# A change to a kernel

A Trainium2 kernel in raw Bass. Each change is traced through the code before it is run; then its result is given, and at the end why.

## The inputs

From the reference program:

~~~python
kernel_name = 'mk_flamingo_gated_d2_seqx_r4_c89df9'
~~~

The reference program's inputs, by name, type and shape:

~~~text
x: float32 [8, 112, 512]
ctx_512: float32 [8, 375, 128]
g_xattn: float32 [2]
g_ffn: float32 [2]
L0_xattn_Wq: float32 [2048, 512]
L0_xattn_w_kc_q: float32 [16, 128, 384]
L0_xattn_w_kc_kv: float32 [16, 128, 128]
L0_xattn_W_qr: float32 [16, 384, 64]
L0_xattn_W_kr: float32 [16, 128, 64]
L0_xattn_Wo: float32 [512, 2048]
L0_ffn_w1: float32 [2048, 512]
L0_ffn_b1: float32 [2048]
L0_ffn_w2: float32 [512, 2048]
L0_ffn_b2: float32 [512]
L1_xattn_Wq: float32 [2048, 512]
L1_xattn_w_kc_q: float32 [16, 128, 384]
L1_xattn_w_kc_kv: float32 [16, 128, 128]
L1_xattn_W_qr: float32 [16, 384, 64]
L1_xattn_W_kr: float32 [16, 128, 64]
L1_xattn_Wo: float32 [512, 2048]
L1_ffn_W0: float32 [2048, 512]
L1_ffn_bias0: float32 [2048]
L1_ffn_W1: float32 [512, 2048]
L1_ffn_bias1: float32 [512]
~~~

## The kernel

This version passes the check below. Parts that the changes do not touch are left out, as marked.

~~~python
from contextlib import ExitStack
import concourse.bass as bass
from concourse import mybir
ALU = mybir.AluOpType
ACT = mybir.ActivationFunctionType
AX_X = mybir.AxisListType.X
F32 = mybir.dt.float32
F16 = mybir.dt.float16
BF16 = mybir.dt.bfloat16
ds = bass.ds
P = 128
B, S, D = 8, 112, 512
L, DC = 375, 128
H, K, DCQ, R = 16, 128, 384, 64
F = 2048
T = B * S
NT = T // P
HALF = T // 2
LC, LP = 3, L // 3
LPAD = L + 1
DK = D // P
QK = DCQ // P
FK = F // P
PAIRS = H // 2
ABS_W = 512
N_ABS = 2 * D * F // (P * ABS_W)
WC = 4
W_SCALE = 64.0
M_SCALE = 1024.0
P_SCALE = 2.0 ** 14
KV_SCALE = 64.0
MAGIC = 1.5 * 2.0 ** 23
EPS = 1e-5
TURN, SCORES, EXPS, NORM = ("T",), ("X",), ("E",), ("N",)
def ropes(u, *blocks):
    return [("B", u, j) for j in blocks]
TENSOR = ([
# ... lines 38 to 55 left out
SCALAR = ([
# ... lines 57 to 74 left out
VECTOR = ([
# ... lines 76 to 93 left out
GPSIMD = ([
# ... lines 95 to 106 left out
MARKS = ("X", "T", "E", "N", "H", "L", "V")
SPLIT_KINDS = ("A", "C", "U", "M", "Q", "R")
def flamingo(nc, x_d, out_d, w, tab):
    with ExitStack() as ctx:
        def sb(name, shape, dt):
            return ctx.enter_context(nc.sbuf_tensor(name, shape, dt))
        def sem(name):
            return ctx.enter_context(nc.semaphore(name))
# ... lines 115 to 130 left out
        rinv = sb("rinv", [P, 2, 2], F32)
        SCRATCH = 17152
        arena = sb("arena", [P, 22528], F32)
        scratch = sb("scratch", [P, SCRATCH], F32)
# ... lines 135 to 195 left out
        ps = ctx.enter_context(nc.psum_tensor("ps", [P, 8, 512], F32))
# ... lines 197 to 208 left out
        s_gate = sem("gates_done")
        def load_pair(sp, layer, q, free=None):
            order = ("qr", "kcq", "wq") if layer == 1 or free is not None else ("wq", "kcq", "qr")
            for n in order + ("kckv", "wo"):
# ... lines 213 to 229 left out
            def __init__(self, tag):
                self.stat = sem(f"{tag}_stats")
                self.moments = sem(f"{tag}_moments")
                self.var = sem(f"{tag}_var_eps")
                self.rstd = sem(f"{tag}_rstd")
                self.normed = sem(f"{tag}_normed")
                self.turned = sem(f"{tag}_transposed")
                self.high = sem(f"{tag}_high")
                self.low = sem(f"{tag}_low")
# ... lines 239 to 242 left out
        def norm_stats(dve, m, t, x):
            nc.vector.bn_stats(n_st[:, t, :], x[:, t, :]).then_inc(m.stat, 1)
            dve.wait_ge(m.stat, t + 1)
            nc.vector.bn_aggr(n_mv[:, t, :], n_st[:, t, :]).then_inc(m.moments, 1)
            dve.wait_ge(m.moments, t + 1)
            nc.vector.tensor_scalar(n_ve[:, t:t + 1], n_mv[:, t, 1:2], EPS, None,
                                    ALU.add).then_inc(m.var, 1)
        def norm_rstd(pool, m, t):
            pool.wait_ge(m.var, t + 1)
            nc.gpsimd.tensor_tensor(n_rstd[:, t:t + 1], n_ve[:, t:t + 1], half_neg[:, 0:1],
                                    ALU.pow).then_inc(m.rstd, 1)
        def norm_apply(dve, m, t, x):
            dve.wait_ge(m.rstd, t + 1)
            if t >= 2:
                dve.wait_ge(m.turned, t - 1)
            nc.vector.tensor_scalar(xn_sb[:, t % 2, :], x[:, t, :], n_mv[:, t, 0:1],
                                    n_rstd[:, t:t + 1], ALU.subtract,
                                    ALU.mult).then_inc(m.normed, 1)
        def norm_turn(pe, m, t, bank, free, banks=1):
            pe.wait_ge(m.normed, t + 1)
            if t >= banks:
                pe.wait_ge(free, t + 1 - banks)
            for c in range(DK):
                last = nc.tensor.transpose(ps[:, bank, c * P:(c + 1) * P],
                                           xn_sb[:, t % 2, c * P:(c + 1) * P], eye)
            last.then_inc(m.turned, 1)
        def norm_high(act, m, t, bank):
            act.wait_ge(m.turned, t + 1)
            nc.scalar.activation(xnT[:, 0, :, t * P:(t + 1) * P],
                                 ps[:, bank, :].rearrange("p (c n) -> p c n", c=DK),
                                 ACT.Copy).then_inc(m.high, 1)
        def norm_low(dve, m, t, bank):
            dve.wait_ge(m.high, t + 1)
            nc.vector.tensor_tensor(xnT[:, 1, :, t * P:(t + 1) * P],
                                    ps[:, bank, :].rearrange("p (c n) -> p c n", c=DK),
                                    xnT[:, 0, :, t * P:(t + 1) * P],
                                    ALU.subtract).then_inc(m.low, 1)
        n0 = Norm("n0")
        s_const = sem("constants_made")
# ... lines 282 to 288 left out
        KV_ROWS = ((0, 112), (112, LP))
        def start_sync(sp):
            sp.dma_start(x_first[:, 0:3], xt_d[:, 0:3]).then_inc(s_x[0], 16)
            sp.dma_start(ident[:, :], tab["ident"]).then_inc(s_ident, 16)
            sp.dma_start(x_first[:, 3:NT], xt_d[:, 3:NT]).then_inc(s_x[1], 16)
            load_pair(sp, 0, 0)
# ... lines 295 to 307 left out
        def start_gpsimd(pool):
# ... lines 309 to 325 left out
            for b in range(0, B, 2):
                nc.gpsimd.tensor_tensor(kvn[0:LP, b:b + 2], kvn[0:LP, b:b + 2],
                                        kvt[0:LP, b:b + 2], ALU.add).then_inc(kv_roped, 1)
        def start_vector(dve):
            dve.wait_ge(s_x[0], 16)
# ... lines 331 to 344 left out
        def start_tensor(pe):
            pe.wait_ge(s_ident, 16)
            for t in range(NT):
                norm_turn(pe, n0, t, 6 + t % 2, n0.low, banks=2)
        def kv_turn(pe, b):
            pe.wait_ge(n0.low, NT)
            pe.wait_ge(kv_roped, b // 2 + 1)
            if b >= 2:
                pe.wait_ge(kv_low, b - 1)
            for c in range(LC):
                last = nc.tensor.transpose(ps[:, 6 + b % 2, c * LP:(c + 1) * LP],
                                           kvn[0:LP, b, c, :], ident[0:LP, 0:LP])
            last.then_inc(kv_turned, 1)
        def kv_halves(act, b):
            act.wait_ge(kv_turned, b + 1)
            nc.scalar.activation(kvT[:, 0, b * L:(b + 1) * L], ps[:, 6 + b % 2, 0:L],
                                 ACT.Copy).then_inc(kv_high, 1)
        def kvn_high(act, b):
            act.wait_ge(kv_roped, b // 2 + 1)
            nc.scalar.activation(kvn_hi[0:LP, b:b + 2], kvn[0:LP, b:b + 2], ACT.Copy,
                                 scale=KV_SCALE).then_inc(kvn_halved, 1)
        def kvn_low(dve, b):
            dve.wait_ge(kvn_halved, b // 2 + 1)
            nc.vector.scalar_tensor_tensor(
                kvn_lo[0:LP, b:b + 2].rearrange("p b c d -> p (b c d)"),
                kvn[0:LP, b:b + 2].rearrange("p b c d -> p (b c d)"), KV_SCALE,
                kvn_hi[0:LP, b:b + 2].rearrange("p b c d -> p (b c d)"),
                ALU.mult, ALU.subtract).then_inc(kvn_split, 1)
        def kv_lows(dve, b):
            dve.wait_ge(kv_high, b + 1)
            nc.vector.tensor_tensor(kvT[:, 1, b * L:(b + 1) * L], ps[:, 6 + b % 2, 0:L],
                                    kvT[:, 0, b * L:(b + 1) * L],
                                    ALU.subtract).then_inc(kv_low, 1)
        asum = stat[:, 216:248]
        w_absed = sem("ternary_weights_abs")
        abs_loaded = [sem(f"ternary_part_loaded{i}") for i in range(2)]
        def attention(layer):
            groups = [g for slot in TENSOR[layer] for g in slot if g[0] not in MARKS]
            order = [g for g in groups if g[0] not in ("S", "K")]
            NG = len(order)
            at = {g: i for i, g in enumerate(order)}
            bank_of = {g: 2 + i % 4 for i, g in enumerate(groups)}
            N_THIS = at["C" if layer == 0 else "Q", 1] + 1
# ... lines 388 to 390 left out
            NS = len(split_order)
# ... lines 392 to 417 left out
            def nth(q, per, k):
                return q * per + k + 1
            def nth_group(q, g):
                return nth(q, NG, at[g]) + (NG if g in this else 0)
            def nth_split(q, g):
                return nth(q, NS, split_at[g]) + (NS if g in this else 0)
            def batch(p, s, back):
                return (p, s - back) if s >= back else (p - 1, s - back + B)
            def is_batch(p):
                return not isinstance(p, int) or 0 <= p < PAIRS
            def first(p):
                return isinstance(p, int) and p < 0
            kv_behind = {5: (0, 1), 6: (2, 3, 4), 7: (5, 6, 7)}
            def runs(p, g):
                if g[0] == "S":
                    return is_batch(batch(p, g[1], 3)[0])
                return is_batch(pair_of(p, g))
            def pair_of(p, g):
                return p if g in this or (g[0] == "K" and g[1] >= 2) else p + 1
            def bank(p, g):
                return ps[:, bank_of[g], :]
            def sums_ps(s):
                return bank(0, ("S", s))[:, 0:2 * S].rearrange("p (h n) -> p h n", h=2)
# ... lines 441 to 462 left out
            def pieces(p, g):
                kind, n = g[0], g[1]
                src = bank(p, g)
                if kind == "A":
                    return src[:, 0:HALF], qhk_hi[:, n % 2, :], qhk_lo[:, n % 2, :], 1.0 / W_SCALE
                if kind in ("C", "Q"):
                    half = slice(n * B // 2, (n + 1) * B // 2)
                    return (src[:, 0:HALF].rearrange("p (b n) -> p b n", b=B // 2),
                            qr_hi[:, half, 0:S], qr_lo[:, half, 0:S], c_scale)
                if kind == "R":
                    return src[:, 0:2 * R], wkr_hi, wkr_lo, W_SCALE
                return src, mq_hi, mq_lo, M_SCALE
            with nc.Block() as block:
# ... lines 476 to 480 left out
                        def free(n):
                            if n == "qr":
                                sp.wait_ge(group_done, nth_group(q - 1, ("R", 0)))
                            elif n in ("kckv", "wo"):
                                sp.wait_ge(group_done, nth_group(q - 1, last_u))
                            elif layer == 0:
                                sp.wait_ge(split_lo, nth(q - 1, 2, 0 if n == "wq" else 1))
                            else:
                                sp.wait_ge(group_done,
                                           nth_group(q - 1, ("M" if n == "wq" else "W", 0)))
                        load_pair(sp, layer, q, free)
                @block.tensor
                def _(pe):
# ... lines 494 to 507 left out
                    def keys(p, g):
                        q, b = pair_of(p, g), g[1]
                        wait_bank(pe, p, g)
                        pe.wait_ge(group_out, nth_group(q, ("R", 0)))
                        if layer == 0 and first(p):
                            pe.wait_ge(kv_low, b + 1)
                        for i, (v, j) in enumerate(((wkr_hi, 0), (wkr_hi, 1), (wkr_lo, 0))):
                            last = nc.tensor.matmul(bank(p, g)[:, 0:L], v,
                                                    kvT[:, j, b * L:(b + 1) * L],
                                                    start=(i == 0), stop=(i == 2))
                        last.then_inc(k_done, 1)
                    def turn(p, s):
                        pe.wait_ge(prob_done, nth(p, B, s))
                        pe.wait_ge(turn_out, nth(p, B, s))
                        for c in range(LC):
                            for hh in range(2):
                                last = nc.tensor.transpose(
                                    turn_ps[0:LP, c, hh * S:(hh + 1) * S],
                                    prob[0:S, s % 2, hh, c * LP:(c + 1) * LP], ident[0:S, 0:S])
                        last.then_inc(turn_done, 1)
                    def weigh(it, slot):
                        p, s = batch(it, slot, 3)
                        pe.wait_ge(turn_out, nth(p, B, s) + 1)
                        if layer == 0 and isinstance(p, int) and p == 0:
                            pe.wait_ge(kvn_split, s // 2 + 1)
                        wait_bank(pe, it, ("S", slot))
                        for c in range(LC):
                            cols = slice(c * 2 * S, (c + 1) * 2 * S)
                            for i, (kv, pr) in enumerate(((kvn_hi, probT_hi), (kvn_hi, probT_lo),
                                                          (kvn_lo, probT_hi))):
                                last = nc.tensor.matmul(bank(it, ("S", slot))[:, 0:2 * S],
                                                        kv[0:LP, s, c, :],
                                                        pr[0:LP, s % 2, cols],
                                                        start=(c == 0 and i == 0),
                                                        stop=(c == LC - 1 and i == 2))
                        last.then_inc(sum_done, 1)
                    def three(out, lhs, rhs, chunks):
                        n = 0
                        for c in range(chunks):
                            for i, j in ((0, 0), (0, 1), (1, 0)):
                                last = nc.tensor.matmul(out, lhs[i](c), rhs[j](c), start=(n == 0),
                                                        stop=(n == 3 * chunks - 1))
                                n += 1
                        return last
                    def group(p, g):
# ... lines 553 to 556 left out
                        if kind == "K":
                            keys(p, g)
                            return
                        q, hh = pair_of(p, g), n % 2
                        out = bank(p, g)
                        wait_bank(pe, p, g)
                        if layer == 0 and first(p) and g == ("A", 0):
                            pe.wait_ge(n0.low, (HALF + P - 1) // P)
                        if kind == "A":
                            pe.wait_ge(split_lo, nth(q, 2, 0))
                            cols = slice((n // 2) * HALF, (n // 2 + 1) * HALF)
                            last = three(out[:, 0:HALF],
                                         [lambda c, v=v: v[:, c, hh * K:(hh + 1) * K]
                                          for v in (wq_hi, wq_lo)],
                                         [lambda c, i=i: xnT[:, i, c, cols] for i in range(2)], DK)
# ... lines 572 to 578 left out
                        if kind == "B":
# ... lines 580 to 582 left out
                            last = three(out[:, 0:HALF],
                                         [lambda c, v=v: v[:, hh, j * P:(j + 1) * P]
                                          for v in (kcq_hi, kcq_lo)],
                                         [lambda c, v=v: v[:, n % 2, :]
# ... lines 587 to 605 left out
                        if kind == "U":
                            pe.wait_ge(raw["kckv"], nth(q, 1, 0) * 16)
                            pe.wait_ge(raw["wo"], nth(q, 1, 0) * 16)
                            last = nc.tensor.matmul(out, raw_kckv[:, hh, :], raw_wo[:, hh, :],
                                                    start=True, stop=True)
                        if kind == "W":
# ... lines 612 to 632 left out
                    def iteration(p, slots=range(B)):
                        for s in slots:
                            for g in TENSOR[layer][s]:
                                if g[0] == "X":
                                    if is_batch(p):
                                        scores(p, s)
                                elif g[0] == "T":
                                    if is_batch(batch(p, s, 2)[0]):
                                        turn(*batch(p, s, 2))
                                elif g[0] not in MARKS and runs(p, g):
                                    group(p, g)
                            if layer == 0 and first(p):
                                for b in kv_behind.get(s, ()):
                                    kv_turn(pe, b)
                    if layer == 0:
                        start_tensor(pe)
                    pe.sem_inc(group_done, N_THIS)
                    pe.sem_inc(turn_done, 2)
                    pe.sem_inc(sum_done, 2)
                    iteration(-1)
                    pe.wait_ge(group_out, NG)
                    if layer == 0:
                        pe.wait_ge(kv_low, B)
                    iteration(0)
                    with pe.Fori(1, PAIRS - 1) as p:
                        iteration(p)
                    iteration(PAIRS - 1)
                    iteration(PAIRS, range(3))
                @block.scalar
                def _(act):
                    def exps(p, s):
                        act.wait_ge(max_done, nth(p, B, s))
                        act.wait_ge(turn_done, nth(p, B, s))
                        for hh in range(2):
                            last = nc.scalar.activation(
                                prob[0:S, s % 2, hh, :], scores_ps[0:S, hh, 0:L], ACT.Exp,
                                bias=mxn[0:S, s % 2, hh:hh + 1],
                                accum_out=rsum[0:S, s % 2, hh:hh + 1])
                        last.then_inc(exp_done, 1)
                    def turned_out(p, s):
                        act.wait_ge(turn_done, nth(p, B, s) + 2)
                        act.wait_ge(sum_done, nth(p, B, s))
                        nc.scalar.activation(
                            probT_hi[0:LP, s % 2, :].rearrange("p (c n) -> p c n", c=LC),
                            turn_ps[0:LP, :, 0:2 * S], ACT.Copy,
                            scale=P_SCALE).then_inc(turn_high, 1)
                    def sums_high(p, s, slot):
                        act.wait_ge(sum_done, nth(p, B, s) + 2)
                        nc.scalar.activation(ctx_hi[:, ds(2 * p, 2), s * S:(s + 1) * S],
                                             sums_ps(slot), ACT.Copy,
                                             scale=1.0 / (P_SCALE * KV_SCALE)).then_inc(sum_high, 1)
                    def keys_out(p, g):
                        q, b = pair_of(p, g), g[1]
                        act.wait_ge(k_done, nth(q, B, b))
                        if not (first(p) or (isinstance(q, int) and q == 0 and b < 2)):
                            act.wait_ge(k_ready, nth(q, B, b - 2))
                        nc.scalar.activation(kr[:, b % 2, 0:L], bank(p, g)[:, 0:L], ACT.Copy,
                                             scale=1.0 / W_SCALE).then_inc(k_out, 1)
                    def group_hi(p, g):
                        if g[0] == "S":
                            sums_high(*batch(p, g[1], 3), g[1])
                        if g[0] == "K":
                            keys_out(p, g)
                        if g[0] not in SPLIT_KINDS:
                            return
                        q = pair_of(p, g)
                        act.wait_ge(group_done, nth_group(q, g))
                        if g[0] == "U":
                            nc.scalar.activation(u_hi[:, ds(2 * q + g[1], 1), :],
                                                 bank(p, g)[:, None, :], ACT.Copy,
                                                 scale=W_SCALE).then_inc(group_high, 1)
                        else:
                            src, hi, _, scale = pieces(p, g)
                            nc.scalar.activation(hi, src, ACT.Copy, scale=scale)\
                                .then_inc(group_high, 1)
                    def weights_high(q, n):
                        name = ("wq", "kcq")[n]
                        act.wait_ge(raw[name], nth(q, 1, 0) * 16)
                        if not (isinstance(q, int) and q == 0):
                            act.wait_ge(group_done, nth_group(q - 1, (("A", 3), ("B", 3, 3))[n]))
                        if n == 0:
                            dst, src = wq_hi.rearrange("p c n -> p (c n)"), raw_wq
                        else:
                            dst, src = kcq_hi.rearrange("p c n -> p (c n)"), raw_kcq
                        nc.scalar.activation(dst, src, ACT.Copy,
                                             scale=W_SCALE).then_inc(split_hi, 1)
                    def iteration(p, slots=range(B)):
                        for s in slots:
                            for g in SCALAR[layer][s]:
                                if g[0] == "T":
                                    if is_batch(batch(p, s, 2)[0]):
                                        turned_out(*batch(p, s, 2))
                                elif g[0] == "E":
                                    if is_batch(p):
                                        exps(p, s)
                                elif g[0] == "H":
                                    if is_batch(p + 1):
                                        weights_high(p + 1, g[1])
                                elif g[0] == "V":
                                    if is_batch(p):
                                        absolute(p, g[1])
                                elif g[0] not in MARKS and runs(p, g):
                                    group_hi(p, g)
                            if layer == 0 and first(p):
                                for b in kv_behind.get(s, ()):
                                    kv_halves(act, b)
                                    if b % 2:
                                        kvn_high(act, b - 1)
                    def load_abs(p, i):
                        act.dma_start(wabs[:, i % 2:i % 2 + 1, :],
                                      w["w12"][ds(p, 1), :, i * ABS_W:(i + 1) * ABS_W]
                                      .rearrange("a p n -> p a n")).then_inc(abs_loaded[i % 2], 16)
                    def absolute(p, i):
                        if not (isinstance(p, int) and p == PAIRS - 1 and i == 3):
                            if not (isinstance(p, int) and p == 0 and i == 0):
                                act.wait_ge(w_absed, 4 * p + i)
                            load_abs(*((p, i + 1) if i < 3 else (p + 1, 0)))
                        act.wait_ge(abs_loaded[i % 2], 32 * p + 16 * (i // 2) + 16)
                        nc.scalar.activation(wabs[:, i % 2, :], wabs[:, i % 2, :], ACT.Abs,
                                             accum_out=asum[:, ds(4 * p + i, 1)])\
                            .then_inc(w_absed, 1)
# ... lines 754 to 767 left out
                def _(dve):
                    def maxima(p, s):
                        dve.wait_ge(scores_done, nth(p, B, s))
                        nc.vector.tensor_reduce(mxn[0:S, s % 2, :], scores_ps[0:S, :, 0:L],
                                                AX_X, ALU.max, negate=True).then_inc(max_done, 1)
                    def reciprocal(p, s):
                        dve.wait_ge(exp_done, nth(p, B, s) + 1)
                        nc.vector.reciprocal(rinv[0:S, s % 2, :],
                                             rsum[0:S, s % 2, :]).then_inc(recip_done, 1)
                    def sums_low(p, s, slot):
                        dve.wait_ge(sum_high, nth(p, B, s))
                        nc.vector.scalar_tensor_tensor(
                            ctx_lo[:, ds(2 * p, 2), s * S:(s + 1) * S], sums_ps(slot),
                            1.0 / (P_SCALE * KV_SCALE),
                            ctx_hi[:, ds(2 * p, 2), s * S:(s + 1) * S],
                            ALU.mult, ALU.subtract).then_inc(sum_out, 1)
                    def rope(p, q, g):
                        _, u, j = g
                        src = bank(p, g)[:, 0:HALF].rearrange("p (b n) -> p b n", b=B // 2)
                        for dst, t in (((roped[:, u % 2, 0], 0), (turned[:, 1], 4)),
                                       ((roped[:, u % 2, 1], 1), (turned[:, 0], 3)),
                                       ((roped[:, u % 2, 2], 2),),
                                       ((turned[:, 2], 5),))[j]:
                            last = nc.vector.tensor_tensor(
                                dst.rearrange("p (b n) -> p b n", b=B // 2), src,
                                ropeq[:, t:t + 1, :].to_broadcast([P, B // 2, S]), ALU.mult)
                        return last
                    def group_lo(p, g):
                        kind, n = g[0], g[1]
                        if kind == "S":
                            sums_low(*batch(p, n, 3), n)
                            return
                        if kind == "K":
                            return
                        q = pair_of(p, g)
                        if kind in SPLIT_KINDS:
                            dve.wait_ge(group_high, nth_split(q, g))
                            if kind == "U":
                                h = ds(2 * q + n, 1)
                                nc.vector.scalar_tensor_tensor(
                                    u_lo[:, h, :], bank(p, g)[:, None, :], W_SCALE, u_hi[:, h, :],
                                    ALU.mult, ALU.subtract).then_inc(group_out, 1)
                            else:
                                src, hi, lo, scale = pieces(p, g)
                                nc.vector.scalar_tensor_tensor(
                                    lo, src, scale, hi, ALU.mult,
                                    ALU.subtract).then_inc(group_out, 1)
                            return
                        dve.wait_ge(group_done, nth_group(q, g))
                        if kind == "G":
                            nc.vector.tensor_copy(wqr.rearrange("p c n -> p (c n)"),
                                                  bank(p, g)[:, 0:DCQ]).then_inc(group_out, 1)
                        if kind == "W":
                            nc.vector.tensor_copy(w_sb, bank(p, g)[:, 0:2 * R])\
                                .then_inc(group_out, 1)
                        if kind == "B":
                            if g[2] in (0, 3) and not (first(p) and n == 0):
                                dve.wait_ge(rope_add, nth(q, 8, 2 * (n - 1) + g[2] // 3))
                            rope(p, q, g).then_inc(group_out, 1)
                    def turned_low(p, s):
                        dve.wait_ge(turn_high, nth(p, B, s))
                        nc.vector.scalar_tensor_tensor(
                            probT_lo[0:LP, s % 2, :].rearrange("p (c n) -> p c n", c=LC),
                            turn_ps[0:LP, :, 0:2 * S], P_SCALE,
                            probT_hi[0:LP, s % 2, :].rearrange("p (c n) -> p c n", c=LC),
                            ALU.mult, ALU.subtract).then_inc(turn_out, 1)
                    def weights_low(q, n):
                        dve.wait_ge(split_hi, nth(q, 2, n))
                        hi, lo, src = ((wq_hi, wq_lo, raw_wq), (kcq_hi, kcq_lo, raw_kcq))[n]
                        nc.vector.scalar_tensor_tensor(
                            lo.rearrange("p c n -> p (c n)"), src, W_SCALE,
                            hi.rearrange("p c n -> p (c n)"), ALU.mult,
                            ALU.subtract).then_inc(split_lo, 1)
                    def iteration(p, slots=range(B)):
                        for s in slots:
                            for g in VECTOR[layer][s]:
                                if g[0] == "X":
                                    if is_batch(p):
                                        maxima(p, s)
                                elif g[0] == "T":
                                    if is_batch(batch(p, s, 2)[0]):
                                        turned_low(*batch(p, s, 2))
                                    if layer == 0 and isinstance(p, int) and p == 0 and s < B // 2:
                                        kvn_low(dve, 2 * s)
                                elif g[0] == "N":
                                    if is_batch(p):
                                        reciprocal(p, s)
                                elif g[0] == "L":
                                    if is_batch(p + 1):
                                        weights_low(p + 1, g[1])
                                elif g[0] not in MARKS and runs(p, g):
                                    group_lo(p, g)
                            if layer == 0 and first(p):
                                for b in kv_behind.get(s, ()):
                                    kv_lows(dve, b)
                    if layer == 0:
                        start_vector(dve)
                    dve.sem_inc(turn_out, 1)
                    dve.sem_inc(group_out, N_THIS)
                    iteration(-1)
                    iteration(0)
                    with dve.Fori(1, PAIRS - 1) as p:
                        iteration(p)
                    iteration(PAIRS - 1)
                    iteration(PAIRS, range(3))
                @block.gpsimd
                def _(pool):
                    def add(q, u, second):
                        pool.wait_ge(group_out, nth_group(q, ("B", u, 3 if second else 1)))
                        rows = slice(2, 3) if second else slice(0, 2)
                        nc.gpsimd.tensor_tensor(roped[:, u % 2, rows], roped[:, u % 2, rows],
                                                turned[:, rows], ALU.add).then_inc(rope_add, 1)
                    def keys_split(q, b):
                        pool.wait_ge(k_out, nth(q, B, b))
                        pool.sem_inc(taken, 1)
                        nc.gpsimd.tensor_copy(kr_hi[:, b % 2, 0:L], kr[:, b % 2, 0:L])\
                            .then_inc(k_high, 1)
                        pool.wait_ge(k_high, nth(q, B, b))
                        nc.gpsimd.tensor_tensor(kr_lo[:, b % 2, 0:L], kr[:, b % 2, 0:L],
                                                kr_hi[:, b % 2, 0:L],
                                                ALU.subtract).then_inc(k_ready, 1)
                    def normalise(p, s):
                        pool.wait_ge(recip_done, nth(p, B, s))
                        pool.sem_inc(taken, 1)
                        for hh in range(2):
                            last = nc.gpsimd.tensor_scalar(
                                prob[0:S, s % 2, hh, :], prob[0:S, s % 2, hh, :],
                                rinv[0:S, s % 2, hh:hh + 1], None, ALU.mult)
                        last.then_inc(prob_done, 1)
                    def iteration(p, slots=range(B)):
                        for s in slots:
                            for g in GPSIMD[layer][s]:
                                if g[0] == "N":
                                    if is_batch(p):
                                        normalise(p, s)
                                elif g[0] == "B" and runs(p, g):
                                    add(pair_of(p, g), g[1], g[2] == 3)
                                elif g[0] == "K" and runs(p, g):
                                    keys_split(pair_of(p, g), g[1])
                    if layer == 0:
                        start_gpsimd(pool)
                        pool.wait_ge(n0.turned, NT)
                    nc.gpsimd.memset(qr_hi[:, :, S:P], 0.0)
                    nc.gpsimd.memset(qr_lo[:, :, S:P], 0.0).then_inc(padded, 1)
                    iteration(-1)
                    iteration(0)
                    with pool.Fori(1, PAIRS - 1) as p:
                        iteration(p)
                    iteration(PAIRS - 1)
        f0_small = stat[:, 160:216].rearrange("p (a b) -> p a b", b=8)
        v1, r1, v2, r2, gs, m1, fac = [f0_small[:, i, 0:NT] for i in range(7)]
        nws = stat[:, 94:96]
        xq_early = xn_sb[:, :, :].rearrange("p a b -> p (a b)").bitcast(BF16)\
            .rearrange("p (t d) -> p t d", d=D)
        N_EARLY = 4
        f0_var = sem("f0_variances")
        f0_rstd1 = sem("f0_rstd1")
        f0_rstd2 = sem("f0_rstd2")
        xq_done = sem("f0_xq")
        def f0_rstd(pool, i, lo, hi):
            pool.wait_ge(f0_var, 2 * i + 1)
            nc.gpsimd.tensor_tensor(r1[:, lo:hi], v1[:, lo:hi], half_neg[:, lo:hi],
                                    ALU.pow).then_inc(f0_rstd1, 1)
            pool.wait_ge(f0_var, 2 * i + 2)
            nc.gpsimd.tensor_tensor(r2[:, lo:hi], v2[:, lo:hi], half_neg[:, lo:hi],
                                    ALU.pow).then_inc(f0_rstd2, 1)
        def f0_scales(dve, link, i, lo, hi):
            a, b, c, d, g, m_, f = [v[:, lo:hi] for v in (v1, r1, v2, r2, gs, m1, fac)]
            nc.vector.tensor_scalar(a, f0_mv[:, lo:hi, 1], EPS, None, ALU.add).then_inc(f0_var, 1)
            link(nc.vector.tensor_scalar(nws, wscale, -1.0 / 127.0, None, ALU.mult))
            dve.wait_ge(f0_rstd1, i + 1)
            link(nc.vector.tensor_tensor(c, b, b, ALU.mult))
            link(nc.vector.tensor_tensor(c, c, f0_mv[:, lo:hi, 1], ALU.mult))
            nc.vector.tensor_scalar(c, c, EPS, None, ALU.add).then_inc(f0_var, 1)
            dve.wait_ge(f0_rstd2, i + 1)
            link(nc.vector.tensor_tensor(d, b, d, ALU.mult))
            link(nc.vector.tensor_tensor(m_, f0_amax[:, lo:hi], d, ALU.mult))
            link(nc.vector.tensor_scalar(m_, m_, EPS, None, ALU.max))
            link(nc.vector.reciprocal(g, m_))
            link(nc.vector.scalar_tensor_tensor(g, g, 127.0, d, ALU.mult, ALU.mult))
            nc.vector.tensor_scalar(f, m_, nws[:, 0:1], None, ALU.mult)
        def f0_quantise(link, t, xq):
            link(nc.vector.tensor_scalar(xc[:, t, :], xc[:, t, :], gs[:, t:t + 1], MAGIC, ALU.mult,
                                         ALU.add))
            nc.vector.tensor_scalar(xq, xc[:, t, :], MAGIC, 127.0, ALU.subtract,
                                    ALU.min).then_inc(xq_done, 1)
        f0_mv = stat[:, 112:112 + 2 * NT].rearrange("p (t k) -> p t k", k=2)
        f0_amax = stat[:, 128:128 + NT]
        wscale = stat[:, 106:108]
        def out_projection(layer, x_from):
# ... lines 958 to 966 left out
            chain = sem(f"{tag}_chain")
            m = Norm(f"n{layer + 1}o") if layer == 1 else None
            asum2 = stat[:, 104:106]
            thr = stat[:, 108:110]
            nthr = stat[:, 110:112]
            with nc.Block() as block:
                @block.sync
                def _(sp):
                    sp.dma_start(x_sb, x_from).then_inc(x_in, 16)
                    if layer == 0:
                        for n in range(2 * WC):
                            if n >= 2:
                                sp.wait_ge(wused, n - 1)
                            sp.dma_start(wraw[:, n % 2, :], w["w12"][n]).then_inc(wload[n % 2], 16)
                    else:
                        for n in range(WC):
                            if n >= 2:
                                sp.wait_ge(wused, n - 1)
                            sp.dma_start(wraw[:, n % 2, :], w["W0"][n]).then_inc(wload[n % 2], 16)
                @block.tensor
                def _(pe):
                    def tile(t, b):
                        for h in range(H):
                            for i, (a, c) in enumerate(((ctx_hi, u_hi), (ctx_hi, u_lo),
                                                        (ctx_lo, u_hi))):
                                last = nc.tensor.matmul(ps[:, b, :], a[:, h, ds(t * P, P)],
                                                        c[:, h, :], start=(h == 0 and i == 0),
                                                        stop=(h == H - 1 and i == 2))
                        last.then_inc(done, 1)
# ... lines 996 to 1016 left out
                def _(pool):
                    if layer == 1:
                        for t in range(NT):
                            norm_rstd(pool, m, t)
                    else:
                        f0_rstd(pool, 0, 0, NT - 1)
                @block.vector
                def _(dve):
                    n_chain = [0]
                    def link(ins):
                        n_chain[0] += 1
                        ins.then_inc(chain, 1)
                        dve.wait_ge(chain, n_chain[0])
                    def add(t):
# ... lines 1031 to 1042 left out
                        link(nc.vector.tensor_scalar(xc[:, t, :], x_sb[:, t, :], f0_mv[:, t, 0:1],
                                                     None, ALU.subtract))
                        link(nc.vector.tensor_reduce(f0_amax[:, t:t + 1], xc[:, t, :], AX_X,
                                                     ALU.max, apply_absolute_value=True))
                    def ternary(n):
                        g, c = n // WC, n % WC
                        dve.wait_ge(wload[n % 2], 16 * (n // 2 + 1))
                        if n >= 1:
                            dve.wait_ge(wused, n)
                        nc.vector.tensor_scalar(junk[:, 0, :], wraw[:, n % 2, :], thr[:, g:g + 1],
                                                None, ALU.is_gt).then_inc(high, 1)
                        dve.wait_ge(high, n + 1)
                        nc.vector.scalar_tensor_tensor(wtern[g][:, c, :], wraw[:, n % 2, :],
                                                       nthr[:, g:g + 1], junk[:, 0, :], ALU.is_lt,
                                                       ALU.subtract).then_inc(wused, 1)
                    def low_half(c):
                        dve.wait_ge(high, c + 1)
                        nc.vector.scalar_tensor_tensor(wsplit_lo[:, c, :], wraw[:, c % 2, :],
                                                       W_SCALE, wsplit_hi[:, c, :], ALU.mult,
                                                       ALU.subtract).then_inc(wused, 1)
                    if layer == 0:
                        dve.wait_ge(w_absed, N_ABS)
# ... lines 1065 to 1089 left out
                def _(act):
                    if layer == 1:
                        for c in range(WC):
                            act.wait_ge(wload[c % 2], 16 * (c // 2 + 1))
                            nc.scalar.activation(wsplit_hi[:, c, :], wraw[:, c % 2, :], ACT.Copy,
                                                 scale=W_SCALE).then_inc(high, 1)
                        for t in range(NT):
                            norm_high(act, m, t, 4 + t % 2)
        def ffn0():
# ... lines 1099 to 1107 left out
            def xq(t):
                return xq_early[:, t, :] if t < N_EARLY else xq_late[:, t - N_EARLY, :]
            SUM, SQUARES, VEPS, RSTD, NMEAN, AMAX, MAXN, RECIP, QSCALE, FACTOR = range(10)
# ... lines 1111 to 1134 left out
            with nc.Block() as block:
                @block.sync
                def _(sp):
                    sp.dma_start(b1, w["b1"].to_broadcast([P, F])).then_inc(s_b1, 16)
                    sp.dma_start(b2, w["b2"].to_broadcast([P, D])).then_inc(s_b2, 16)
                    load_pair(sp, 1, 0)
                    for t in range(NT):
                        sp.wait_ge(xout, t + 1)
                        sp.dma_start(tab["x_mid"][:, t, :], x_sb[:, t, :]).then_inc(kept, 16)
                    sp.wait_ge(kept, 16 * NT)
# ... lines 1145 to 1151 left out
                    def quantise(t):
                        pool.wait_ge(h_var, t + 1)
                        nc.gpsimd.tensor_tensor(sc[:, t, RSTD:RSTD + 1], sc[:, t, VEPS:VEPS + 1],
                                                half_neg[:, 0:1], ALU.pow).then_inc(hrstd, 1)
                        pool.wait_ge(hscale, t + 1)
                        nc.gpsimd.tensor_scalar(h_sb[:, t % 3, :], h_sb[:, t % 3, :],
                                                sc[:, t, QSCALE:QSCALE + 1], MAGIC, ALU.mult,
                                                ALU.add).then_inc(shifted, 1)
# ... lines 1160 to 1168 left out
                def _(dve):
                    n_chain = [0]
                    def link(ins):
                        n_chain[0] += 1
                        ins.then_inc(chain, 1)
                        dve.wait_ge(chain, n_chain[0])
                    def front(t):
                        if t >= 3:
                            dve.wait_ge(hq_done, t - 2)
                        for n in range(4):
                            dve.wait_ge(up_done, 4 * t + n + 1)
                            nc.vector.scalar_tensor_tensor(
                                h_sb[:, t % 3, n * 512:(n + 1) * 512], ps[:, n, :],
                                fac[:, t:t + 1], b1[:, n * 512:(n + 1) * 512], ALU.mult,
                                ALU.add).then_inc(h_done, 1)
                    def mean(t):
                        s = sc[:, t, :]
                        dve.wait_ge(gelu_done, t + 1)
                        nc.vector.tensor_scalar(s[:, NMEAN:NMEAN + 1], s[:, SUM:SUM + 1], -1.0 / F,
                                                None, ALU.mult).then_inc(h_mean, 1)
                    def scale(t):
                        s = sc[:, t, :]
                        dve.wait_ge(squared, t + 1)
# ... lines 1192 to 1206 left out
                    def rounded(t):
                        dve.wait_ge(shifted, t + 1)
                        if t >= 2:
                            dve.wait_ge(hqT_ps, t - 1)
                        nc.vector.tensor_scalar(hq[:, t % 2, :], h_sb[:, t % 3, :], MAGIC, 127.0,
                                                ALU.subtract, ALU.min).then_inc(hq_done, 1)
                    def finish(t):
                        dve.wait_ge(down_done, t + 1)
                        dve.wait_ge(xb_done, t + 1)
                        nc.vector.scalar_tensor_tensor(x_sb[:, t, :], ps[:, 7, :],
                                                       sc[:, t, FACTOR:FACTOR + 1], x_sb[:, t, :],
                                                       ALU.mult, ALU.add).then_inc(xout, 1)
                        dve.wait_ge(xout, t + 1)
                        norm_stats(dve, m, t, x_sb)
# ... lines 1221 to 1242 left out
                    def turn_x(t):
                        pe.wait_ge(xq_done, t + 1)
                        if t >= 1:
                            pe.wait_ge(xqT_sb, t)
                        for c in range(DK):
                            at = 4 * 1024 + c * P
                            last = nc.tensor.transpose(psb[:, at:at + P],
                                                       xq(t)[:, c * P:(c + 1) * P], identb[:, :])
                        last.then_inc(xqT_ps, 1)
                    def up(t):
                        pe.wait_ge(xqT_sb, t + 1)
                        for n in range(4):
                            if t >= 1:
                                pe.wait_ge(h_done, 4 * t - 3 + n)
                            for c in range(DK):
                                last = nc.tensor.matmul(ps[:, n, :], xqT[:, t % 2, c, :],
                                                        wtern[0][:, c, n * 512:(n + 1) * 512],
                                                        start=(c == 0), stop=(c == DK - 1))
                            last.then_inc(up_done, 1)
                    def turn_h(t):
                        pe.wait_ge(hq_done, t + 1)
                        if t >= 1:
                            pe.wait_ge(hqT_sb, t)
                        for c in range(FK):
                            at = 5 * 1024 + c * P
                            last = nc.tensor.transpose(psb[:, at:at + P],
                                                       hq[:, t % 2, c * P:(c + 1) * P],
                                                       identb[:, :])
                        last.then_inc(hqT_ps, 1)
                    def down(t):
                        pe.wait_ge(hqT_sb, t + 1)
                        if t >= 1:
                            pe.wait_ge(xout, t)
                        for c in range(FK):
                            last = nc.tensor.matmul(ps[:, 7, :], hqT[:, t % 2, c, :],
                                                    wtern[1][:, c // 4,
                                                             (c % 4) * 512:(c % 4 + 1) * 512],
                                                    start=(c == 0), stop=(c == FK - 1))
                        last.then_inc(down_done, 1)
# ... lines 1282 to 1297 left out
                def _(act):
                    act.preload_act_table(ACT.Gelu)
                    def xqT_out(t):
                        act.wait_ge(xqT_ps, t + 1)
                        nc.scalar.activation(xqT[:, t % 2].rearrange("p c n -> p (c n)"),
                                             psb[:, 4 * 1024:4 * 1024 + D],
                                             ACT.Copy).then_inc(xqT_sb, 1)
                    xqT_out(0)
                    xqT_out(1)
                    for k in range(NT + 5):
# ... lines 1308 to 1325 left out
                        if 0 <= k - 2 < NT:
# ... lines 1327 to 1330 left out
                            nc.scalar.activation(hqT[:, t % 2].rearrange("p c n -> p (c n)"),
                                                 psb[:, 5 * 1024:5 * 1024 + F],
                                                 ACT.Copy).then_inc(hqT_sb, 1)
                        if 0 <= k - 5 < NT:
                            norm_high(act, m, k - 5, 4)
        def ffn1():
# ... lines 1337 to 1351 left out
            with nc.Block() as block:
                @block.sync
                def _(sp):
                    sp.dma_start(b1, w["bias1"].to_broadcast([P, D])).then_inc(b_loaded, 16)
                    for n in range(WC):
                        if n >= 2:
                            sp.wait_ge(w_used, n - 1)
                        sp.dma_start(wraw[:, n % 2, :], w["W1"][n]).then_inc(w_loaded[n % 2], 16)
                    for t in range(NT):
                        sp.wait_ge(x_done, t + 1)
                        sp.dma_start(out_t[:, t, :], x_sb[:, t, :]).then_inc(stored, 16)
                    sp.wait_ge(stored, 16 * NT)
                @block.tensor
                def _(pe):
                    def up(j, f, bank, n):
                        pe.wait_ge(gelu_done, n + 1)
                        for c in range(DK):
                            for i, v in enumerate((wsplit_hi, wsplit_lo)):
                                last = nc.tensor.matmul(ps[:, bank, 0:HALF],
                                                        v[:, c, ds(f * P, P)],
                                                        xnT[:, 0, c, j * HALF:(j + 1) * HALF],
                                                        start=(c == 0 and i == 0),
                                                        stop=(c == DK - 1 and i == 1))
                        last.then_inc(up_done, 1)
                    def down(t, bank):
                        pe.wait_ge(rounded, t + 1)
                        for c in range(FK):
                            cols = slice((c % 4) * 512, (c % 4 + 1) * 512)
                            for i, v in enumerate((w1_hi, w1_lo)):
                                last = nc.tensor.matmul(ps[:, bank, :], dT[:, c, ds(t * P, P)],
                                                        v[:, c // 4, cols],
                                                        start=(c == 0 and i == 0),
                                                        stop=(c == FK - 1 and i == 1))
                        last.then_inc(down_done, 1)
# ... lines 1386 to 1396 left out
                def _(act):
# ... lines 1398 to 1400 left out
                    def gelu(j, f, bank):
                        act.wait_ge(up_done, j * FK + f + 1)
                        nc.scalar.activation(dT[:, ds(f, 1), j * HALF:(j + 1) * HALF],
                                             ps[:, bank:bank + 1, 0:HALF], ACT.Gelu,
                                             bias=bias0[:, ds(f, 1)],
                                             scale=1.0 / W_SCALE).then_inc(gelu_done, 1)
                    with act.Fori(0, FK // 8) as g:
                        for i in range(8):
                            gelu(0, 8 * g + i, i % 4)
                            if i % 4 == 0:
                                act.wait_ge(w_loaded[i // 4], 16 * g + 16)
                                nc.scalar.activation(w1_hi[:, ds(2 * g + i // 4, 1), :],
                                                     wraw[:, i // 4:i // 4 + 1, :], ACT.Copy,
                                                     scale=W_SCALE).then_inc(high, 1)
                    with act.Fori(0, FK // 4) as g:
                        for i in range(4):
                            gelu(1, 4 * g + i, i)
                @block.vector
                def _(dve):
                    dve.sem_inc(rounded, 2)
                    for c in range(WC):
                        dve.wait_ge(high, c + 1)
                        nc.vector.scalar_tensor_tensor(w1_lo[:, c, :], wraw[:, c % 2, :], W_SCALE,
                                                       w1_hi[:, c, :], ALU.mult,
                                                       ALU.subtract).then_inc(w_used, 1)
                    dve.wait_ge(b_loaded, 16)
                    for t in range(NT):
# ... lines 1428 to 1443 left out
def kernel(**inputs):
# ... lines 1445 to 1482 left out
    def table(length, dim):
        inv = (np.float32(1.0) / np.float32(10000.0) ** (np.arange(0, dim, 2, dtype=np.float32)
                                                         / np.float32(dim))).astype(np.float32)
        f = np.arange(length, dtype=np.float32)[:, None] * inv[None, :]
        sign = np.where(np.arange(dim) < dim // 2, -1, 1).astype(np.float32)
        return np.repeat(np.cos(f), 2, axis=1), np.repeat(np.sin(f), 2, axis=1) * sign
# ... lines 1489 to 1495 left out
    def dram(name, a):
        return nc.dram_tensor(name, a.shape, mybir.dt.from_np(a.dtype), kind="ExternalInput").ap()
    w = {k: dram("in_" + k, a) for k, a in arrays.items()}
    tab = {k: dram("const_" + k, a.astype(np.float32)) for k, a in const.items()}
    tab["x_mid"] = nc.dram_tensor("x_mid", (P, NT, D), F32).ap()
    out = nc.dram_tensor("out", (B, S, D), F32, kind="ExternalOutput").ap()
# ... lines 1502 to 1507 left out
~~~

## The check

Each version is built for the chip and then run in the instruction-level simulator with its race detector on. The run must end, and the outputs must be finite and agree with the reference within bounds. A version can fail by a data race, a semaphore race, a deadlock, NaN or inf, wrong values, a read of memory that it has not written, or a refusal by the build. The simulator fills memory that was never written with NaN and refuses most reads of bytes that still belong to an earlier tile.

## Change 1, to the kernel above

~~~diff
--- before.py
+++ after.py
@@ -674,8 +674,7 @@
                         act.wait_ge(sum_done, nth(p, B, s))
                         nc.scalar.activation(
                             probT_hi[0:LP, s % 2, :].rearrange("p (c n) -> p c n", c=LC),
-                            turn_ps[0:LP, :, 0:2 * S], ACT.Copy,
-                            scale=P_SCALE).then_inc(turn_high, 1)
+                            turn_ps[0:LP, :, 0:2 * S], ACT.Copy).then_inc(turn_high, 1)
                     def sums_high(p, s, slot):
                         act.wait_ge(sum_done, nth(p, B, s) + 2)
                         nc.scalar.activation(ctx_hi[:, ds(2 * p, 2), s * S:(s + 1) * S],
@@ -826,11 +825,11 @@
                             rope(p, q, g).then_inc(group_out, 1)
                     def turned_low(p, s):
                         dve.wait_ge(turn_high, nth(p, B, s))
-                        nc.vector.scalar_tensor_tensor(
+                        nc.vector.tensor_tensor(
                             probT_lo[0:LP, s % 2, :].rearrange("p (c n) -> p c n", c=LC),
-                            turn_ps[0:LP, :, 0:2 * S], P_SCALE,
+                            turn_ps[0:LP, :, 0:2 * S],
                             probT_hi[0:LP, s % 2, :].rearrange("p (c n) -> p c n", c=LC),
-                            ALU.mult, ALU.subtract).then_inc(turn_out, 1)
+                            ALU.subtract).then_inc(turn_out, 1)
                     def weights_low(q, n):
                         dve.wait_ge(split_hi, nth(q, 2, n))
                         hi, lo, src = ((wq_hi, wq_lo, raw_wq), (kcq_hi, kcq_lo, raw_kcq))[n]
@@ -892,7 +891,7 @@
                         for hh in range(2):
                             last = nc.gpsimd.tensor_scalar(
                                 prob[0:S, s % 2, hh, :], prob[0:S, s % 2, hh, :],
-                                rinv[0:S, s % 2, hh:hh + 1], None, ALU.mult)
+                                rinv[0:S, s % 2, hh:hh + 1], P_SCALE, ALU.mult, ALU.mult)
                         last.then_inc(prob_done, 1)
                     def iteration(p, slots=range(B)):
                         for s in slots:
~~~

### Trace

1. The diff, in order.
 - Hunk 1, `turned_out` on ScalarE: the Copy from `turn_ps[0:LP, :, 0:2 * S]` to `probT_hi` loses `scale=P_SCALE`. The increment of `turn_high` stays.
 - Hunk 2, `turned_low` on VectorE: `scalar_tensor_tensor(turn_ps * P_SCALE - probT_hi)` becomes `tensor_tensor(turn_ps - probT_hi)` into `probT_lo`. The increment of `turn_out` stays.
 - Hunk 3, `normalise` on GpSimd: `tensor_scalar(prob, rinv, None, mult)` becomes `tensor_scalar(prob, rinv, P_SCALE, mult, mult)`, in place, once per `hh`. The increment of `prob_done` stays.

2. Values. Before: `prob = e * rinv`, transposed, then `hi = f16(t * 2**14)` and `lo = t * 2**14 - hi`. After: `prob = e * rinv * 2**14`, transposed, then `hi = f16(t)` and `lo = t - hi`. Is the scale lost or applied twice? Readers of `prob` in the printed code are `turn` (transpose) and `normalise` itself; `exps` overwrites it for each batch. `sums_high` and `sums_low` still divide by `P_SCALE * KV_SCALE`. One factor in and one out, so the scale balances.

3. Exactness. 2**14 is a power of two, so multiplying fp32 `e * rinv` by it rounds nothing unless something overflows or is subnormal. Probabilities are at most about 1, so `prob` is at most about 16384. The fp16 limit is 65504, the same value for `probT_hi` as before. No inf arises.

4. Does the transpose carry the larger values? `turn` transposes `prob[0:S, s % 2, hh, c * LP:(c + 1) * LP]` against `ident[0:S, 0:S]` into `turn_ps`. The declaration of `prob` is in omitted lines. If `prob` were fp16, its ordinary probabilities would already be rounded and the `lo` half would be nearly pointless; `ident` also serves fp32 `kvn` in `kv_turn`, and both turned tensors are split into hi and lo. This points to F32. Even in fp16, 16384 fits, and small values would gain range. A power of two changes no relative rounding. This closes on the range.

5. Operands of `tensor_scalar` on GpSimd. `prob` and `rinv` lie in SBUF, with no PSUM operand. The first scalar is a `[112, 1]` pointer and the second an immediate. Is a pointer together with an immediate legal? `norm_apply` uses two pointers, and `quantise` on GpSimd uses `sc[..., QSCALE], MAGIC, ALU.mult, ALU.add`, a pointer followed by an immediate on the same engine. The form matches that one; both ops here are arithmetic. An immediate is fp32 and 16384.0 is exact. Closed.

6. Operands of the new `tensor_tensor` on VectorE. in0 is `turn_ps[0:125, :, 0:224]`, PSUM, shape [125, 3, 224]; in1 is `probT_hi[0:LP, s % 2, :]` rearranged with c=3, giving [125, 3, 224]; the output has the same shape in SBUF. Only one tensor input is from PSUM, which the Trainium skill's page "PSUM — Partial Sum Buffer" allows. in1 is the narrower half and in0 fp32: are mixed dtypes accepted? `norm_low` and `kv_lows` do precisely this with `xnT` and `kvT` halves, PSUM minus SBUF half into a half. The ALU computes in fp32. Legal.

7. Argument order: `tensor_tensor(out, in0, in1, ALU.subtract)` gives in0 - in1, as `norm_low` relies on. The old form gave `(in0 * scalar) - in1`. The sign is the same.

8. Activation without scale. `norm_high` and `kv_halves` call `activation(..., ACT.Copy)` with no scale, so the default is 1, and those values come out unscaled. Source [125, 3, 224] and destination are unchanged.

9. Ordering at s = 0, 1, 7. `normalise(p, s)` waits `recip_done >= 8p + s + 1`; `turn` waits `prob_done >= 8p + s + 1` and `turn_out` of the same value (seeded 1). `turned_out` waits `turn_done >= 8p + s + 3` (seeded 2) and `sum_done >= 8p + s + 1`. `turned_low` waits `turn_high >= 8p + s + 1`, incremented once per call. For p=0: s=0 needs 1, s=1 needs 2, s=7 needs 8; for p=7, s=7 it needs 64. No increment moved or vanished. `prob` is still written in place by the same instructions over the same bytes, with the two `hh` halves disjoint, so no new race appears.

10. Accuracy of the softmax division: is `e * rinv` followed by the scale different from before? The first product rounds in fp32 as before and the second is exact. If GpSimd kept the intermediate at higher precision, one final rounding would give the same or better. `rsum` and `rinv` carry no scale.

11. Other writers of `prob`, such as padding, and consumers in omitted lines (`scores`, `weigh`, `start_scalar`) cannot be read in full; `weigh` as printed reads, of the probabilities, only `probT_hi` and `probT_lo`, whose contents are unchanged.

12. Weighing: no fault found. The riskiest new access is the GpSimd `tensor_scalar` with pointer and immediate, closed by the same form in `quantise`; the scale is closed by `sums_high`'s `1.0 / (P_SCALE * KV_SCALE)`. The forecast is a pass with essentially the same numbers.

Verdict before the run: it passes the check (chance of passing: 95 in 100).

### Result

The version passed the check. It also gave the right result on a Trainium2 chip.

## Why change 1 passed

A near version produced NaN or inf:

~~~text
NonfiniteError: scratch has 82307 nonfinite elements, 97.98452380952381%
~~~

From that version to this one:

~~~diff
--- before.py
+++ after.py
@@ -675,6 +675,5 @@
                         nc.scalar.activation(
                             probT_hi[0:LP, s % 2, :].rearrange("p (c n) -> p c n", c=LC),
-                            turn_ps[0:LP, :, 0:2 * S], ACT.Copy,
-                            scale=P_SCALE).then_inc(turn_high, 1)
+                            turn_ps[0:LP, :, 0:2 * S], ACT.Copy).then_inc(turn_high, 1)
                     def sums_high(p, s, slot):
                         act.wait_ge(sum_done, nth(p, B, s) + 2)
@@ -827,9 +826,9 @@
                     def turned_low(p, s):
                         dve.wait_ge(turn_high, nth(p, B, s))
-                        nc.vector.scalar_tensor_tensor(
+                        nc.vector.tensor_tensor(
                             probT_lo[0:LP, s % 2, :].rearrange("p (c n) -> p c n", c=LC),
-                            turn_ps[0:LP, :, 0:2 * S], P_SCALE,
+                            turn_ps[0:LP, :, 0:2 * S],
                             probT_hi[0:LP, s % 2, :].rearrange("p (c n) -> p c n", c=LC),
-                            ALU.mult, ALU.subtract).then_inc(turn_out, 1)
+                            ALU.subtract).then_inc(turn_out, 1)
                     def weights_low(q, n):
                         dve.wait_ge(split_hi, nth(q, 2, n))
~~~

`P_SCALE` must enter exactly once between `exps` and `sums_high`, which divides by `P_SCALE * KV_SCALE`. The change multiplies it in earlier, in `normalise`, so the later factor has to go. The line that keeps this right is `turn_ps[0:LP, :, 0:2 * S], ACT.Copy)` with no scale, matched by the plain `ALU.subtract` in `turned_low`.

The near version shows what these prevent. It already scaled in `normalise` but still had `scale=P_SCALE` in `turned_out`, so `probT_hi` received p * 2**28. The average probability over 375 keys is about 0.0027, which becomes about 716,000, far above the fp16 limit of 65504; anything above about 0.00024 overflows. The message gives 82307 elements as 97.98%, so the total is 84000 = 125 * 672, exactly one written slice of `probT_hi` (LP partitions by 3 * 2 * 112 columns). The message names only `scratch`, so the tile and the fp16 type are likely, not stated.

With a single factor, the largest value is about 16384. 2**14 is a power of two, so the fp32 product only changes exponent and both halves come out as before. The range rule comes from the code and the number format. The check passed and the chip run was right.

The trace in hindsight. The forecast was right. Steps 2 and 3 decided it: one factor in, one out, and a peak of 16384 under 65504. No step that bears on the verdict is false; step 11 lists `weigh` among the omitted lines, though its body is printed in full. Step 4 inferred F32 for `prob`, whose declaration is left out, and steps 3 and 6 took the half types from usage. The result settles that the pointer with immediate on GpSimd (step 5) and the mixed-type `tensor_tensor` from PSUM (step 6) are accepted and give right values, on the chip too. Step 2 asked about a scale applied twice, which is the fault of the near version. The counts in step 9 recompute: 8p + s + 1, seeds 1 and 2, and 64 at p=7, s=7.

To carry over. When a change moves a scale factor to an earlier stage, check that every later stage drops it, in both the high and the low half, and that the largest value at each narrow write still fits the type.
